# A change to a kernel

A Trainium2 kernel in Tile. Each change is traced through the code before it is run; then its result is given, and at the end why.

## The reference

~~~python
import numpy as np
import jax
import jax.numpy as jnp
def _softmax(x, axis=-1):
    return jax.nn.softmax(x, axis=axis)
def _gelu(x):
    return jax.nn.gelu(x, approximate=True)
def _silu(x):
    return jax.nn.silu(x)
def _sigmoid(x):
    return jax.nn.sigmoid(x)
def _layernorm(x, axis=-1, eps=1e-05):
    m = jnp.mean(x, axis=axis, keepdims=True)
    v = jnp.var(x, axis=axis, keepdims=True)
    return (x - m) / jnp.sqrt(v + eps)
def _scatter_add(tgt, idx, src, axis=0):
    return tgt.at[idx].add(src)
def _segment_sum(src, seg, n):
    return jax.ops.segment_sum(src, seg, n)
kernel_name = 'mk_gnn_preln_d2_gnn_r8_844b83'
def setup_inputs(seed: int=0):
    np.random.seed(seed)
    _w = jnp.asarray
    def _rec_inputs():
        import jax
        import jax.numpy as jnp
        _gk = jax.random.key(seed)
        x = -0.0002117 + 1 * jax.random.normal(jax.random.fold_in(_gk, 1), (6250, 512), jnp.float32)
        src = jax.random.randint(jax.random.fold_in(_gk, 2), (100000,), 0, 6250, jnp.int32)
        dst = jnp.minimum((6250 * jax.random.uniform(jax.random.fold_in(_gk, 3), (100000,)) ** 2.0).astype(jnp.int32), 49999)
        _o = jnp.argsort(dst, stable=True)
        src = src[_o]
        dst = dst[_o]
        edge_attr_8 = jax.random.uniform(jax.random.fold_in(_gk, 13), (100000, 8), jnp.float32, 0.0, 1)
        return (x, src, dst, edge_attr_8)
    x, src, dst, edge_attr_8 = _rec_inputs()
    def _L0_gnn_setup():
        import jax, jax.numpy as jnp
        import numpy as np
        N = 6250
        E = 100000
        IN_DIM = 512
        OUT_DIM = 64
        NUM_HEADS = 8
        NEG_SLOPE = 0.2
        key = jax.random.key(seed)
        ks = jax.random.split(key, 8)
        feat = jax.random.normal(ks[0], (N, IN_DIM), dtype=jnp.float32)
        dist = jax.random.uniform(ks[1], (E, NUM_HEADS), dtype=jnp.float32)
        src = jax.random.randint(ks[2], (E,), 0, N, dtype=jnp.int32)
        dst = jax.random.randint(ks[3], (E,), 0, N, dtype=jnp.int32)
        W = jax.random.normal(ks[4], (NUM_HEADS * OUT_DIM, IN_DIM), dtype=jnp.float32) / np.sqrt(IN_DIM)
        b = jax.random.normal(ks[5], (NUM_HEADS * OUT_DIM,), dtype=jnp.float32) * 0.01
        w_att_src = jax.random.normal(ks[6], (NUM_HEADS, OUT_DIM), dtype=jnp.float32)
        w_att_dst = jax.random.normal(ks[7], (NUM_HEADS, OUT_DIM), dtype=jnp.float32)
        return {'feat': feat, 'dist': dist, 'src': src, 'dst': dst, 'W': W, 'b': b, 'w_att_src': w_att_src, 'w_att_dst': w_att_dst}
    _L0_gnn_all = _L0_gnn_setup()
    _L0_gnn_in = {k: v for k, v in _L0_gnn_all.items() if k in ('W', 'b', 'w_att_src', 'w_att_dst')}
    del _L0_gnn_all
    def _L1_gnn_setup():
        import jax, jax.numpy as jnp
        import numpy as np
        N_NODES = 1250
        N_EDGES = 20000
        IN_DIM = 512
        OUT_DIM = 512
        LN_EPS = 1e-05
        key = jax.random.key(seed)
        k_x, k_src, k_ws, k_wn = jax.random.split(key, 4)
        x = jax.random.normal(k_x, (N_NODES, IN_DIM), dtype=jnp.float32)
        edge_src = jax.random.randint(k_src, (N_EDGES,), 0, N_NODES, dtype=jnp.int32)
        edge_dst = jnp.repeat(jnp.arange(N_NODES, dtype=jnp.int32), N_EDGES // N_NODES)
        deg = jnp.full((N_NODES,), float(N_EDGES // N_NODES), dtype=jnp.float32)
        scale = 1.0 / np.sqrt(IN_DIM)
        W_self = jax.random.normal(k_ws, (OUT_DIM, IN_DIM), dtype=jnp.float32) * scale
        W_neigh = jax.random.normal(k_wn, (OUT_DIM, IN_DIM), dtype=jnp.float32) * scale
        bias = jnp.zeros((OUT_DIM,), dtype=jnp.float32)
        gamma = jnp.ones((OUT_DIM,), dtype=jnp.float32)
        beta = jnp.zeros((OUT_DIM,), dtype=jnp.float32)
        return {'x': x, 'edge_src': edge_src, 'edge_dst': edge_dst, 'deg': deg, 'W_self': W_self, 'W_neigh': W_neigh, 'bias': bias, 'gamma': gamma, 'beta': beta}
    _L1_gnn_all = _L1_gnn_setup()
    _L1_gnn_in = {k: v for k, v in _L1_gnn_all.items() if k in ('W_self', 'W_neigh', 'bias', 'gamma', 'beta')}
    del _L1_gnn_all
    return {'x': x, 'src': src, 'dst': dst, 'edge_attr_8': edge_attr_8, 'L0_gnn_W': _L0_gnn_in['W'], 'L0_gnn_b': _L0_gnn_in['b'], 'L0_gnn_w_att_src': _L0_gnn_in['w_att_src'], 'L0_gnn_w_att_dst': _L0_gnn_in['w_att_dst'], 'L1_gnn_W_self': _L1_gnn_in['W_self'], 'L1_gnn_W_neigh': _L1_gnn_in['W_neigh'], 'L1_gnn_bias': _L1_gnn_in['bias'], 'L1_gnn_gamma': _L1_gnn_in['gamma'], 'L1_gnn_beta': _L1_gnn_in['beta']}
def reference(x, src, dst, edge_attr_8, L0_gnn_W, L0_gnn_b, L0_gnn_w_att_src, L0_gnn_w_att_dst, L1_gnn_W_self, L1_gnn_W_neigh, L1_gnn_bias, L1_gnn_gamma, L1_gnn_beta):
    import jax
    import jax.numpy as jnp
    def _L0_gnn_ref(feat, dist, src, dst, W, b, w_att_src, w_att_dst):
        import jax, jax.numpy as jnp
        import numpy as np
        N = 6250
        E = 100000
        IN_DIM = 512
        OUT_DIM = 64
        NUM_HEADS = 8
        NEG_SLOPE = 0.2
        h = jax.nn.leaky_relu(feat @ W.T + b, negative_slope=NEG_SLOPE)
        h = h.reshape(N, NUM_HEADS, OUT_DIM)
        e_src = jnp.sum(h * w_att_src, axis=-1)
        e_dst = jnp.sum(h * w_att_dst, axis=-1)
        e = jax.nn.leaky_relu(e_src[src] + e_dst[dst], negative_slope=NEG_SLOPE)
        m = jax.ops.segment_max(e, dst, num_segments=N)
        ex = jnp.exp(e - m[dst])
        s = jax.ops.segment_sum(ex, dst, num_segments=N)
        a = ex / s[dst] * dist
        msg = h[src] * a[:, :, None]
        out = jax.ops.segment_sum(msg, dst, num_segments=N)
        return out.reshape(N, NUM_HEADS * OUT_DIM)
    def _L1_gnn_ref(x, edge_src, edge_dst, deg, W_self, W_neigh, bias, gamma, beta):
        import jax, jax.numpy as jnp
        import numpy as np
        N_NODES = 1250
        N_EDGES = 20000
        IN_DIM = 512
        OUT_DIM = 512
        LN_EPS = 1e-05
        n = x.shape[0]
        h_self = jnp.einsum('nd,od->no', x, W_self)
        neigh_sum = jax.ops.segment_sum(x[edge_src], edge_dst, num_segments=n)
        neigh_mean = neigh_sum / jnp.maximum(deg, 1.0)[:, None]
        h_neigh = jnp.einsum('nd,od->no', neigh_mean, W_neigh)
        h = h_self + h_neigh + bias
        mu = jnp.mean(h, axis=-1, keepdims=True)
        var = jnp.mean(jnp.square(h - mu), axis=-1, keepdims=True)
        h = (h - mu) * jax.lax.rsqrt(var + LN_EPS)
        return h * gamma + beta
    deg = jnp.maximum(jax.ops.segment_sum(jnp.ones(dst.shape, jnp.float32), dst, num_segments=6250), 1.0)
    h = jnp.maximum(_layernorm(x, axis=-1), 0.0)
    x = x + _L0_gnn_ref(h, edge_attr_8, src, dst, L0_gnn_W, L0_gnn_b, L0_gnn_w_att_src, L0_gnn_w_att_dst)
    h = jnp.maximum(_layernorm(x, axis=-1), 0.0)
    x = x + _L1_gnn_ref(h, src, dst, deg, L1_gnn_W_self, L1_gnn_W_neigh, L1_gnn_bias, L1_gnn_gamma, L1_gnn_beta)
    return x
_drawn_inputs = setup_inputs
def setup_inputs(seed=0):
    import zlib
    import numpy as np
    out = dict(_drawn_inputs(seed))
    spreads = {'L1_gnn_bias': (0.0, 0.1), 'L1_gnn_gamma': (1.0, 0.2), 'L1_gnn_beta': (0.0, 0.1)}
    factors = {'L0_gnn_b': 8.0}
    for name, (base, spread) in spreads.items():
        noise = np.random.default_rng([zlib.crc32(name.encode()), seed]).standard_normal(out[name].shape)
        drawn = base * np.exp(spread * noise) if base else spread * noise
        out[name] = jnp.asarray(drawn.astype(out[name].dtype))
    for name, factor in factors.items():
        out[name] = (out[name] * factor).astype(out[name].dtype)
    return out
~~~

## The kernel

This version passes the check below. Parts that the changes do not touch are left out, as marked.

~~~python
from contextlib import ExitStack
import concourse.bass as bass
import concourse.tile as tile
from concourse import mybir
from concourse.bass import ds
from concourse._compat import with_exitstack
FT = mybir.dt.float32
FR = mybir.dt.float32r
I32 = mybir.dt.int32
AF = mybir.ActivationFunctionType
OP = mybir.AluOpType
AX = mybir.AxisListType
N, D, E, H = 6250, 512, 100000, 8
# ... lines 14 to 16 left out
NQ = 4
NL = 196
ES = NL * 128
T = 3
NW = 66
M = 64
LA = 2
NB = 4
KR = 9
# ... lines 26 to 33 left out
AW = 521
GRP = (4, 2, 1, 1)
CH = 10
# ... lines 37 to 39 left out
def gnn_kernel(ctx, tc, x, srcp, dstp, attrp, wt0, b0, wsrc, wdst, wts, wtn, bias1, gamma1, beta1, out):
    nc = tc.nc
    V, A, G, S, P = nc.vector, nc.scalar, nc.gpsimd, nc.sync, nc.tensor
# ... lines 43 to 51 left out
    h1_d = dram("h1_d", [NP, D])
# ... lines 53 to 55 left out
    def bank(tag, bufs=1):
        if tag == "m":
            m_[0] ^= 1
            tag, bufs = ("b", "f")[m_[0]], 1
        return ps.tile([128, 512], FT, name="ps_" + tag, tag=tag, bufs=bufs)
# ... lines 61 to 133 left out
    def load_weight(tmp, w, name, eng=A):
        raw = tmp.tile([128, 4, D], FT, name=name + "_raw", bufs=1)
# ... lines 136 to 138 left out
    def split_weight(keep, raw, name, engs=(V, V, V, V)):
        hi = keep.tile([128, 4, D], FR, name=name + "_whi")
        lo = keep.tile([128, 4, D], FR, name=name + "_wlo")
        for k in range(4):
            A.activation(hi[:, k], raw[:, k], AF.Copy)
            engs[k].tensor_tensor(out=lo[:, k], in0=raw[:, k], in1=hi[:, k].bitcast(FT), op=OP.subtract)
        return hi, lo
    def rstd_of(pool, var, width, name, dest=None, n=None):
        n = n or width
        v, y, t_ = (pool.tile([128, width], FT, name=name + "_" + c)[:, 0:n] for c in "vyt")
        V.scalar_tensor_tensor(v, var, 1.0, epsc.to_broadcast([128, n]), op0=OP.mult, op1=OP.add)
        yield
        yield from root_of(v, y, t_, dest)
        return y if dest is None else dest
    def root_of(v, y, t_, dest=None):
        A.activation(y, v, AF.Ln)
        A.activation(y, y, AF.Exp, scale=-0.5)
# ... lines 156 to 160 left out
        V.scalar_tensor_tensor(y if dest is None else dest, t_, 1.5, y, op0=OP.add, op1=OP.mult)
# ... lines 162 to 165 left out
    rpos = con.tile([128, KR], FT, name="rpos")
# ... lines 167 to 174 left out
    dpool = pro.enter_context(tc.tile_pool(name="dpool", bufs=2))
    tmp = pro.enter_context(tc.tile_pool(name="tmp", bufs=1))
# ... lines 177 to 181 left out
    def load_x(g):
        n, t0 = sizes[g], first[g]
        xg[g] = dpool.tile([128, 5, D], FT, name="xg", bufs=4)
# ... lines 185 to 194 left out
    ip = pro.enter_context(tc.tile_pool(name="ip", bufs=1))
    bqi = ip.tile([128, 3], I32, name="bqi")
    S.dma_start(bqi, bass.AP(tensor=dstp.tensor, offset=dstp.offset + 1 + E // 4, ap=[[0, 128], [E // 4, 3]]),
                allow_slow_non_contiguous=True)
# ... lines 199 to 210 left out
    def i_convert():
        A.activation(dnf, dn, AF.Copy)
        yield
        A.activation(dpf, dp, AF.Copy)
# ... lines 215 to 230 left out
    def i_starts():
        yield
        yield
        p = bank("s")
        P.matmul(p[:, 0:4], ones, cnt, start=True, stop=True)
# ... lines 236 to 252 left out
    def attr_load(c):
        nt = min(CH * T, NL - c * CH * T)
        AN[c] = attrs[0:NQ * CH * T]
        for q in range(NQ):
            S.dma_start(attrs[q * nt:(q + 1) * nt, :],
                        attrp[ds(sreg[q] + c * CH * T * 128, nt * 128), :].rearrange("(t e) h -> t (e h)", e=128))
# ... lines 259 to 264 left out
    def i_float():
        for a_, b_ in ((dnnf, dnn), (snf, sn), (dppf, dpp)):
            for q in range(0, NQ, 2):
                A.activation(a_[:, q:q + 2], b_[:, q:q + 2], AF.Copy)
                yield
    dstt = ip.tile([128, NQ, NL], FT, name="dstt")
    def i_turn(srcs, dest, f):
        p = bank("z")
        pv = p[:, 0:392].rearrange("p (q t) -> p q t", q=4)
        for q in range(NQ):
            P.transpose(pv[:, q], srcs[:, q, f], ident[0:98, 0:98])
        A.activation(dest[:, :, f * 98:f * 98 + 98], pv, AF.Copy)
        yield
    def i_pen():
# ... lines 279 to 284 left out
        for q in range(NQ):
            for f in range(2):
                S.dma_start(pen_d[q * H:q * H + H, f * ES // 2:(f + 1) * ES // 2].rearrange("h (p e) -> p h e", e=128),
                            pen[:, q, None, f].to_broadcast([98, H, 128]))
# ... lines 289 to 295 left out
    def i_base():
        V.tensor_copy(dfr, dstt[0:1, :, 0:NL:T])
        V.tensor_scalar(bmx, bhi[0:1, :], -float(M), 0.0, op0=OP.add, op1=OP.max)
        V.tensor_tensor(out=br, in0=dfr, in1=bmx.unsqueeze(2).to_broadcast([1, NQ, NW]), op=OP.min)
# ... lines 300 to 307 left out
    def i_spread():
        for row, dest in ((br, bbs), (dfr, dfb)):
            p = bank("z")
            pv = p[:, 0:NQ * NW]
            P.matmul(pv, ones[0:1, :], row.rearrange("p q w -> p (q w)"), start=True, stop=True)
            yield
            V.tensor_copy(dest.rearrange("p q w -> p (q w)"), pv)
            yield
    def i_rel():
        w = NW - 1
        for q in range(NQ):
            p_, q2 = divmod(q, 2)
            G.tensor_tensor(out=dsr[:, 0:w, p_, :, q2], in0=dstt[:, q, 0:w * T].rearrange("p (w j) -> p w j", j=T),
                            in1=bbs[:, q, 0:w].unsqueeze(2).to_broadcast([128, w, T]), op=OP.subtract)
            G.tensor_tensor(out=dsr[:, w, p_, 0:1, q2], in0=dstt[:, q, w * T:w * T + 1], in1=bbs[:, q, w:w + 1],
                            op=OP.subtract)
            yield
    def i_shift():
        for q in range(NQ):
            p_, q2 = divmod(q, 2)
            r = slice(64 * q2, 64 * q2 + 64)
            V.tensor_tensor(out=shp[r, p_, 1:NW], in0=bbs[r, q, 1:NW], in1=bbs[r, q, 0:NW - 1], op=OP.subtract)
        yield
        rf = ip.tile([128, KR - 1], FT, name="rf")
        rm = ip.tile([128, KR - 1], FT, name="rm")
        V.memset(rpos, 0.0)
        rp = rpos[:, 1:KR]
        for q in range(NQ):
            V.tensor_tensor(out=rf, in0=dfb[:, q, 1:KR], in1=bbs[:, q, 0:KR - 1], op=OP.subtract)
# ... lines 337 to 342 left out
    R = 64
    sl = {}
    def i_slot1():
        G.iota(sl_at, pattern=[[SB, 10], [1, SA_]], base=S0, channel_multiplier=0, allow_small_or_imprecise_dtypes=True)
        G.iota(spare, pattern=[[0, 16], [1, 8]], base=SPARE, channel_multiplier=0, allow_small_or_imprecise_dtypes=True)
# ... lines 348 to 382 left out
    def i_slot2():
        p = bank("s")
        P.transpose(p[0:R, 0:R], sl["key"].to_broadcast([R, R]), ident[0:R, 0:R])
# ... lines 386 to 392 left out
        p2 = bank("z")
        P.matmul(p2[0:R, 0:2], pm, sl["rk"], start=True, stop=True)
# ... lines 395 to 402 left out
    def i_slot3():
        p = bank("s")
        P.transpose(p[0:R, 0:R], sl["u"].to_broadcast([R, R]), ident[0:R, 0:R])
# ... lines 406 to 414 left out
        oh = ip.tile([R, 128], FT, name="oh_s")
        V.tensor_scalar(oh, iota[0:R, 0:128], tcol, None, op0=OP.is_equal)
        r50 = ip.tile([R, 2], FT, name="r50")
        V.scalar_tensor_tensor(oh2, oh, 1.0, spare[0:R], op0=OP.mult, op1=OP.mult, accum_out=r50[:, 1:2])
# ... lines 419 to 421 left out
        p2 = bank("z")
        P.matmul(p2[0:1, 0:128], r50[:, 0:1], oh, start=True, stop=True)
# ... lines 424 to 428 left out
    def i_flag():
        f = ip.tile([1, 8], FT, name="fl")
        n = NW - 1 - KR
# ... lines 432 to 437 left out
        V.tensor_tensor(out=wn, in0=wn, in1=b1.unsqueeze(2).to_broadcast([1, NQ, NW]), op=OP.min)
# ... lines 439 to 456 left out
        e1 = dstt[0:1, :, KR * T + LA:(NW - 1) * T:T]
        V.tensor_tensor(out=wn[:, :, 0:n], in0=e1, in1=b1.unsqueeze(2).to_broadcast([1, NQ, n]), op=OP.is_le)
        V.tensor_tensor(out=br[:, :, 0:n], in0=e1, in1=dfr[:, :, KR:NW - 1], op=OP.is_equal)
# ... lines 460 to 480 left out
    def stats(t):
# ... lines 482 to 486 left out
        if by_act(t):
            junk = dpool.tile([128, D], FT, name="junk_a", bufs=1)
            A.activation(junk, xg[g][:, i], AF.Copy, scale=-1.0 / D, accum_out=av[:, i, 0:1])
            A.activation(junk, xg[g][:, i], AF.Square, bias=av[:, i, 0:1], accum_out=av[:, i, 1:2])
# ... lines 491 to 496 left out
    def scales(g):
# ... lines 498 to 500 left out
        parts = [(mv[:, 0:sp], slice(0, sp), 1.0, -1.0)] + ([(av[:, sp:n], slice(sp, n), 1.0 / D, 1.0)] if sp < n else [])
        for m, c, f, _ in parts:
            V.scalar_tensor_tensor(v[:, c], m[:, :, 1], f, epsc.to_broadcast([128, m.shape[1]]), op0=OP.mult, op1=OP.add)
# ... lines 504 to 509 left out
    def product(pt, hi, lo, whi_, wlo_, last, stop=False):
        for k in range(4):
            for a_, w_ in ((hi, whi_), (hi, wlo_), (lo, whi_)):
                P.matmul(pt, a_[:, k], w_[:, k], start=not last[0], stop=stop and k == 3 and w_ is whi_ and a_ is lo)
                last[0] = True
    def norm(t):
        g, i = where[t]
        st["hn", t] = hn = dpool.tile([128, D], FT, name="hn")
        A.activation(hn, xg[g][:, i], AF.Identity, scale=rsg[g][:, i:i + 1], bias=nbg[g][:, i:i + 1])
    def turn(t):
        hn = st.pop(("hn", t))
        pt = bank("tb"[t % 2])
        for k in range(4):
            P.transpose(pt[:, k * 128:k * 128 + 128], hn[:, k * 128:k * 128 + 128], ident)
        hi = dpool.tile([128, 4, 128], FR, name="hi", bufs=4)
        A.activation(hi.rearrange("p k n -> p (k n)"), pt, AF.Relu)
        lo = dpool.tile([128, 4, 128], FR, name="lo", bufs=4)
# ... lines 527 to 529 left out
    def multiply(t):
# ... lines 531 to 534 left out
        P.matmul(pm, ones_r, brow0, start=False, stop=True)
        st["pm", t] = pm
    def mult(t):
        pm = st.pop(("pm", t))
        raw = dpool.tile([128, D], FT, name="raw")
        A.activation(raw, pm, AF.Copy)
        hr = dpool.tile([128, RW + H], FT, name="hr", bufs=5)
        V.scalar_tensor_tensor(hr[:, 0:D], pm, 0.2, raw, op0=OP.mult, op1=OP.max)
        pr = dpool.tile([128, 2, D], FT, name="pr", bufs=3)
        if t < NT - 2:
            G.tensor_tensor(out=pr, in0=hr[:, None, 0:D].to_broadcast([128, 2, D]), in1=watt, op=OP.mult)
            st["pr", t] = (pr, hr)
            return
        for a, (dest, c) in enumerate(((h0_d, slice(0, RW)), (ed_d, slice(RW, RW + H)))):
# ... lines 549 to 620 left out
    cb = bank("c")
# ... lines 622 to 624 left out
    kp = ctx.enter_context(tc.tile_pool(name="kp", bufs=1))
    keep = kp.tile([128, LATES + 1, D], FT, name="keep")
    lay0 = ExitStack()
    gp = lay0.enter_context(tc.tile_pool(name="gp", bufs=1))
    penb = [gp.tile([NQ * H, T * 128 + 1], FT, name=f"penb{i}") for i in range(4)]
    gbuf = gp.tile([128, NB, NQ, T, RW], FT, name="gbuf")
    lp = lay0.enter_context(tc.tile_pool(name="lp", bufs=2))
    GT, ES_, OHs, OHTs, PEN, AT, ZP, E_, PB, ET, MF, MR, NX, EX, AA, WS, WC, CS, FP, FD, RS, F9, SA, AP_ = ({} for _ in range(24))
    breg = {}
    def njof(k):
        return T if k < NW - 1 else 1
    def base(k, q):
        k -= k % GRP[q]
        if (k, q) not in breg:
            breg[k, q] = S.value_load(btab[0:1, q, k:k + 1], min_val=0, max_val=N - M)
        return breg[k, q]
    def gather(k):
        GT[k] = g_ = gbuf[:, k % NB]
        tiles = [(q, j) for q, j in TILES if j < njof(k)]
        if k >= NW - 3:
            tiles.sort(key=lambda t: t[1])
        for q, j in tiles:
            c = k * T + j
            G.indirect_dma_start(out=g_[:, q, j, :], out_offset=None, in_=h0_d,
                                 in_offset=bass.IndirectOffsetOnAxis(ap=idx[:, q, c:c + 1], axis=0))
    def attr_turn(k, h):
        c, kk = divmod(k, CH)
        if kk == CH - 3 + h // 4 and (k < 0 or (c + 1) * CH < NW):
            c += 1
            nt = min(CH * T, NL - c * CH * T)
            if h == 0:
# ... lines 656 to 662 stand in the diff
                AN.pop(c)
    def attr_copy(k, h):
        if h in AP_:
            pv = AP_.pop(h)
            A.activation(AT[k // CH + 1][:, h:h + 4, 0:pv.shape[2]], pv, AF.Copy)
    def ed_tile(k, p):
        return edb[k // GRP[1] % 3 if p == 0 else 3 + k % 3]
    def load_edges(k):
        n = njof(k) * 128
        for p in (1, 0):
            if p == 0 and k % GRP[1]:
                continue
            eb = ed_tile(k, p)
            for q2 in range(2):
                S.dma_start(eb[64 * q2:64 * q2 + 64, (2 * p + q2) * H:(2 * p + q2 + 1) * H], ed_d[ds(base(k, 2 * p + q2), M), :])
        PEN[k] = pn = penb[k % 4]
        S.dma_start(pn[:, 0:n + 1], pen_d[:, k * T * 128:k * T * 128 + n + 1])
    def onehot(k, bufs=5):
        nj = njof(k)
        OHs[k] = oh = lp.tile([128, 2, T, 2, M], FT, name="oh", bufs=bufs)
        if nj == T:
            V.tensor_tensor(out=oh.rearrange("p a j b n -> p (a j b) n"),
                            in0=c_iota[:, None, :].to_broadcast([128, 4 * T, M]),
                            in1=dsr[:, k].rearrange("p a j b -> p (a j b)").unsqueeze(2).to_broadcast([128, 4 * T, M]),
                            op=OP.is_equal)
        else:
            for p in range(2):
                V.tensor_tensor(out=oh[:, p, 0], in0=c_iota[:, None, :].to_broadcast([128, 2, M]),
                                in1=dsr[:, k, p, 0, :].unsqueeze(2).to_broadcast([128, 2, M]), op=OP.is_equal)
    def carry_sel(k, dt=FT):
        CS[k] = cs = lp.tile([128, 2, 128], dt, name="cs")
        V.tensor_tensor(out=cs, in0=c_kj[:, None, :].to_broadcast([128, 2, 128]),
                        in1=shp[:, :, k:k + 1].to_broadcast([128, 2, 128]), op=OP.is_equal)
    def front_turn(k, p):
        if p == 0:
            OHTs[k] = lp.tile([128, 2, T * 128], FT, name="oht")
        FP[k, p] = pt = bank("t")
        for j in range(njof(k)):
            P.transpose(pt[:, j * 128:j * 128 + 128], OHs[k][:, p, j].rearrange("e b n -> e (b n)"), ident)
    def front_copy(k, p):
        n = njof(k) * 128
        A.activation(OHTs[k][:, p, 0:n], FP.pop((k, p))[:, 0:n], AF.Copy)
    def front_dst(k):
        n = njof(k) * 128
        oht = OHTs.pop(k)
        ZP[k] = z = bank("z")
        for p in range(2):
            P.matmul(z[0:NQ * H, 0:n], ed_tile(k, p), oht[:, p, 0:n], start=(p == 0), stop=False, skip_group_check=True)
    def parts(k, i):
        return range(0, min(LA, njof(k))) if i == 0 else range(LA, njof(k))
    def soft_src(k, i):
        for j in parts(k, i):
            P.matmul(ZP[k][0:NQ * H, j * 128:j * 128 + 128], ES_[k, i][:, j - i * LA], ident, start=False, stop=True,
                     skip_group_check=True)
        ES_.pop((k, i), None)
    def soft_pick(k, i):
        js = parts(k, i)
        if js:
            ES_[k, i] = es = lp.tile([128, (LA, T - LA)[i], NQ * H], FT, name=f"es{i}")
            A.activation(es[:, 0:len(js)].rearrange("p j (q h) -> p j q h", q=NQ),
                         GT[k][:, :, js[0]:js[-1] + 1, D:RW].rearrange("p q j h -> p j q h"), AF.Copy)
    def soft_copy(k):
        n = njof(k) * 128
        E_[k] = e = lp.tile([NQ * H, T * 128], FT, name="e")
        A.activation(e[:, 0:n], ZP[k][0:NQ * H, 0:n], AF.Copy)
    def max_before(k):
        n = njof(k) * 128
# ... lines 730 to 732 left out
    def max_ahead(k):
        n = min(LA, njof(k)) * 128
        NX[k] = nx = lp.tile([NQ * H, LA * 128], FT, name="nx", bufs=1)
        V.tensor_tensor_scan(nx[:, n - 1::-1], PEN[k][:, n:0:-1], ZP[k][0:NQ * H, n - 1::-1], ms[0:NQ * H], op0=OP.add,
                             op1=OP.max)
    def max_all(k):
        n = njof(k) * 128
        MR[k] = mr = lp.tile([NQ * H, T * 128], FT, name="mr")
        V.tensor_tensor_scan(mr[:, n - 1::-1], PEN.pop(k)[:, n:0:-1], MF[k][:, n - 1::-1],
                             NX.pop(k + 1)[:, 0:1] if k + 1 < NW else ms[0:NQ * H], op0=OP.add, op1=OP.max)
        MF.pop(k - 1, None)
        MR.pop(k - 2, None)
    def soft_turn(k, i):
        if i == 0:
            PB[k] = bank("b")
        pb = PB[k][:, 0:2 * T * NQ * H].rearrange("p (i j c) -> p i j c", i=2, j=T)
        src = (E_, MR)[i][k]
        for j in range(njof(k)):
            P.transpose(pb[:, i, j], src[:, j * 128:j * 128 + 128], ident[0:NQ * H, 0:NQ * H])
    def soft_back(k):
        ET[k] = t_ = lp.tile([128, 2, T * NQ * H], FT, name="et")
        w = njof(k) * NQ * H
        A.activation(t_[:, :, 0:w], PB[k][:, 0:2 * T * NQ * H].rearrange("p (i w) -> p i w", i=2)[:, :, 0:w], AF.Copy)
        E_.pop(k)
    def leaky(k):
        w = njof(k) * NQ * H
# ... lines 759 to 761 left out
    def soft_sub(k):
        e, m = (ET[k][:, i, 0:njof(k) * NQ * H] for i in range(2))
        V.tensor_tensor(out=e, in0=e, in1=m, op=OP.subtract)
    def soft_exp(k):
        nj = njof(k)
        EX[k] = ex = exs[k % 2]
        e = ET.pop(k)[:, 0].rearrange("p (j q h) -> p j q h", j=T, q=NQ)
        A.activation(ex[:, 0:nj, :, 0:H], e[:, 0:nj], AF.Exp)
    def weigh(k):
        nj = njof(k)
        AA[k] = aa = c_aa[:, k % 2 * 96:k % 2 * 96 + 96].rearrange("p (j q h) -> p j q h", j=T, q=NQ)
        c, kk = divmod(k, CH)
        nt = min(CH * T, NL - c * CH * T)
        at = AT[c][:, :, 0:NQ * nt].rearrange("p h (q t) -> p t q h", q=NQ)
        V.tensor_tensor(out=aa[:, 0:nj], in0=EX[k][:, 0:nj, :, 0:H], in1=at[:, kk * T:kk * T + nj], op=OP.mult)
        if nj == T:
            A2[k] = a2 = lp.tile([128, T, NQ, H], FT, name="aa")
            j0 = 0 if k in IDLE else T - 1
            V.tensor_copy(a2[:, j0:T], aa[:, j0:T])
    def fac_leaky(k):
        FD[k] = fd = lp.tile([NQ * H, 4], FT, name="fd")
        for i, c in enumerate((MR[k - 1][:, T * 128 - 1:T * 128], MR[k][:, 0:1])):
            V.scalar_tensor_tensor(fd[:, i:i + 1], c, 0.2, c, op0=OP.mult, op1=OP.max)
    def fac_sub(k):
        fd = FD[k]
        V.tensor_scalar(fd[:, 2:3], fd[:, 0:1], fd[:, 1:2], 0.0, op0=OP.subtract, op1=OP.min)
    def fac_exp(k):
        A.activation(FD[k][:, 3:4], FD[k][:, 2:3], AF.Exp)
    def fac_rows(k):
        RS[k] = rs = lp.tile([NQ * H, 256], FT, name="rsel", bufs=1)
        V.tensor_scalar(rs, iota[0:NQ * H], rpos[0:NQ * H, k:k + 1], None, op0=OP.is_equal)
    def fac_diag(k):
        V.tensor_scalar(rhsf[k % 2][0:NQ * H, 0:H], diag[0:NQ * H, 0:H], FD.pop(k)[:, 3:4], None, op0=OP.mult)
    def fac_spread(k):
        FP[k] = pv = bank("b")[:, 0:32].rearrange("p (a c) -> p a c", a=2)[:, :, 0:H + 1]
        rs = RS.pop(k)
        for p in range(2):
# ... lines 799 to 805 stand in the diff
        V.tensor_tensor(out=f9[:, :, 0:H + 1], in0=FP.pop(k), in1=f9[:, :, H + 1:H + 2].to_broadcast([128, 2, H + 1]),
                        op=OP.add)
    def rescale(k):
        f9 = F9.pop(k)
        WC[k] = wc = lp.tile([128, 2, AW], FT, name="wc", bufs=1)
        ws = WS[k - 1]
        V.tensor_tensor(out=wc[:, :, 0:D].rearrange("p a (h d) -> p a h d", h=H),
                        in0=ws[:, :, 0:D].rearrange("p a (h d) -> p a h d", h=H),
                        in1=f9[:, :, 0:H].unsqueeze(3).to_broadcast([128, 2, H, D // H]), op=OP.mult)
        V.tensor_tensor(out=wc[:, :, D:AW], in0=ws[:, :, D:AW], in1=f9[:, :, 0:H + 1], op=OP.mult)
    BK, SV, A2 = {}, {}, {}
    IDLE = (NW - 3, NW - 2)
    def message(k, p, i):
        if i < njof(k) - (njof(k) == T and not (p and k in IDLE)):
            eng = G if p and i and k in IDLE else V
            q = slice(2 * p, 2 * p + 2)
            x4 = GT[k][:, q, i, 0:D].rearrange("p b (h d) -> p b h d", h=H)
            eng.tensor_tensor(out=x4, in0=x4, in1=(AA if eng is V else A2)[k][:, i, q].unsqueeze(3).to_broadcast([128, 2, H, D // H]),
                              op=OP.mult)
    def message_part(k):
        if njof(k) == T:
            x3 = GT[k][:, 0, T - 1, 0:D // 2].rearrange("p (h d) -> p h d", d=D // H)
            V.tensor_tensor(out=x3, in0=x3, in1=AA[k][:, T - 1, 0, 0:H // 2].unsqueeze(2).to_broadcast([128, H // 2, D // H]),
                            op=OP.mult)
    def message_act(k, p, i):
        if njof(k) == T and p and k in IDLE:
            if i == 0:
                message(k, p, T - 1)
        elif njof(k) == T:
            q2, h0 = divmod(4 * i, H)
            for h in range(h0, h0 + 4):
                x_ = GT[k][:, 2 * p + q2, T - 1, h * 64:h * 64 + 64]
                A.activation(x_, x_, AF.Copy, scale=A2[k][:, T - 1, 2 * p + q2, h:h + 1])
# ... lines 839 to 863 stand in the diff
    def evac(k, p):
        w, sv = BK.pop((k, p)), SV[k]
        if p == 0:
# ... lines 867 to 873 stand in the diff
    acc_st = {}
    def store(k, p, acc, width):
        for q2 in range(2):
            q = 2 * p + q2
            if k % GRP[q] == GRP[q] - 1 or k == NW - 1:
                i_ = S.dma_start(acc[ds(base(k, q), M), :], WS[k][64 * q2:64 * q2 + 64, p, 0:width])
                for qq in range(q):
                    if (k, qq) in acc_st:
# ... lines 882 to 889 stand in the diff
            for o in others:
                tc.declare_no_dep(i_.ins, o.ins, reason="rows of another slot")
            others.append(i_)
            S.nop()
    def slot_load(s, r=None):
        if r is None:
            r = S.value_load(tab[0:1, s:s + 1], min_val=0, max_val=NP - 128)
        sa = lp.tile([128, AW], FT, name="sa0")
        S.dma_start(sa, acc0_d[ds(r, 128), :])
        sx = lp.tile([128, D], FT, name="sx", bufs=3) if s + 1 != LATE[0] else keep[:, LATES]
        S.dma_start(sx, x[ds(r, 128), :])
        SA[s] = (r, sa, sx)
    def residual(s, sa, sx, engs=(V, V)):
        sa3 = sa[:, 0:D].rearrange("p (h d) -> p h d", h=H)
        rec = slc[:, s, 0:H]
        if engs[0] is V:
            rec = c_rec[:, 0:H]
            V.tensor_copy(rec, slc[:, s, 0:H])
        engs[0].tensor_tensor(out=sa3, in0=sa3, in1=rec.unsqueeze(2).to_broadcast([128, H, D // H]), op=OP.mult)
        yield
        engs[1].tensor_tensor(out=sx, in0=sx, in1=sa[:, 0:D], op=OP.add)
        yield
    def slot_run(s, engs=(V, V)):
        r, sa, sx = SA.pop(s)
        V.tensor_scalar(slc[:, s, 0:H + 1], sa[:, D:AW], 1.0, None, op0=OP.max)
        yield
        V.reciprocal(slc[:, s, 0:H + 1], slc[:, s, 0:H + 1])
        yield
        yield from residual(s, sa, sx, engs)
        s6 = lp.tile([128, 6], FT, name="s6_0")
        V.bn_stats(s6, sx)
        yield
        mv = lp.tile([128, 2], FT, name="mv_0")
        V.bn_aggr(mv, s6)
        yield
        y = yield from rstd_of(lp, mv[:, 1:2], 1, "s0", slc[:, s, 9:10])
        V.scalar_tensor_tensor(slc[:, s, 10:11], mv[:, 0:1], -1.0, y, op0=OP.mult, op1=OP.mult)
        yield
        A.activation(sx, sx, AF.Relu, scale=y, bias=slc[:, s, 10:11])
        if s + 1 == LATE[0]:
            DONE.append((r, sx))
        else:
            S.dma_start(h1_d[ds(r, 128), :], sx)
# ... lines 933 to 943 stand in the diff
            f(k, *a)
    def later(f, end=NW):
        return lambda k, *a: f(k, *a) if 0 < k < end else None
    def evac1(k):
        evac(k, 1)
        for p in range(2):
            store(k, p, acc0_d, AW)
    def evac0(k):
        evac(k, 0)
    tail = len(SLOT)
    def slot(w):
# ... lines 955 to 988 stand in the diff
            if name[0:2] == "AT":
                (attr_copy if name[3:] else attr_turn)(k, 4 * int(name[2]))
            elif name == "S":
                step(sl_)
            elif name == "L":
                step(last)
            else:
                d, f, *a = STEPS[name]
                when(k + d, f, *a)
        if NW - 6 < k <= NW - 2:
# ... lines 999 to 1006 stand in the diff
    run(last)
    for r, hs in DONE:
        S.dma_start(h1_d[ds(r, 128), :], hs)
    DONE.clear()
    lmv = lp.tile([128, LATES, 2], FT, name="lmv", bufs=1)
    LHALF = (range(0, 4), range(4, LATES))
    def late_part(i):
        return slc[:, LATE[i[0]]:LATE[i[-1]] + 1]
    def late_ones(i):
        c = late_part(i)[:, :, 0:H + 1]
        V.tensor_scalar(c, late_sa[:, i[0]:i[-1] + 1, D:AW], 1.0, None, op0=OP.max)
        V.reciprocal(c, c)
    def late_mult(i):
        sa = late_sa[:, i]
        if i % 3 == 2:
            for h in range(H):
                c = slice(h * 64, h * 64 + 64)
                A.activation(sa[:, c], sa[:, c], AF.Copy, scale=slc[:, LATE[i], h:h + 1])
        else:
            step(residual(LATE[i], sa, keep[:, i], (G, G)))
# ... lines 1027 to 1036 left out
    def late_relu(i):
        sa, c = late_sa[:, i], slc[:, LATE[i]]
        A.activation(sa[:, 0:D], keep[:, i], AF.Relu, scale=c[:, 9:10], bias=c[:, 10:11])
        apart(S.dma_start(h1_d[ds(ROW[LATE[i]], 128), :], sa[:, 0:D]), LATE[i], late0)
# ... lines 1041 to 1074 left out
    def gather1(k):
        for p in range(2):
            GT[k, p] = g_ = g1.tile([128, 2, T, D], FT, name="g")
            for j in range(njof(k)):
                for q2 in range(2):
                    c = k * T + j
                    G.indirect_dma_start(out=g_[:, q2, j, :], out_offset=None, in_=h1_d[0:NT * 128, :],
                                         in_offset=bass.IndirectOffsetOnAxis(ap=idx[:, 2 * p + q2, c:c + 1], axis=0))
    lay1 = ExitStack()
    wp1 = ctx.enter_context(tc.tile_pool(name="wp1", bufs=1))
    g1 = lay1.enter_context(tc.tile_pool(name="gp1", bufs=5))
    own1 = wp1.tile([128, LATES, D], FT, name="own1")
    small = lay1.enter_context(tc.tile_pool(name="small1", bufs=5))
    with tc.tile_pool(name="raw1", bufs=1) as tmp:
# ... lines 1089 to 1098 left out
    lp = lay1.enter_context(tc.tile_pool(name="lp1", bufs=2))
    WS.clear()
    HL = {}
    s_ = [0]
    def bank_s():
        s_[0] = (s_[0] + 1) % 3
        return bank("s") if s_[0] == 0 else bank("w", 2)
    def add_up1(k, p, j):
        if j >= njof(k):
            return
        if j == 0:
            BK[p] = bank_s()
        for q2 in range(2):
            P.matmul(BK[p][64 * q2:64 * q2 + 64, :], OHs[k][:, p, j, q2], GT[k, p][:, q2, j, :], start=(j == 0),
                     stop=False, skip_group_check=True)
    def finish1(k, p):
        w = BK.pop(p)
        if k:
            for part in HL.pop((k - 1, p)):
                P.matmul(w, CS[k][:, p], part, start=False, stop=True, skip_group_check=True)
        BK[k, p] = w
        GT.pop((k, p))
        if p:
            OHs.pop(k)
            CS.pop(k, None)
    def evac1_(k, p):
        if p == 0:
            WS[k] = lp.tile([128, 2, D], FT, name="ws")
        A.activation(WS[k][:, p], BK.pop((k, p)), AF.Copy)
        store(k, p, acc1_d, D)
        if p:
            WS.pop(k - 2, None)
    def carry_split(k, p):
        hi = lp.tile([128, D], FR, name=f"chi{p}", bufs=1)
        lo = lp.tile([128, D], FR, name=f"clo{p}", bufs=1)
        V.tensor_copy(hi, WS[k][:, p])
        V.tensor_tensor(out=lo, in0=WS[k][:, p], in1=hi.bitcast(FT), op=OP.subtract)
        HL[k, p] = (hi, lo)
    def slot1_load(s, r=None):
        if r is None:
# ... lines 1139 to 1141 left out
        sx = lp.tile([128, D], FT, name="sx1", bufs=4)
# ... lines 1143 to 1150 left out
    def own_place(s):
        n = s - LATE[0]
        return own1[:, n] if n >= 0 else keep[:, LATES] if n == -1 else attrs[:, (n + 3) * D:(n + 4) * D]
    def own_run(s):
# ... lines 1155 to 1161 left out
        pm = bank("m", 2)
        product(pm, hi, lo, wsh, wsl, [False])
        P.matmul(pm, ones_r, rows1, start=False, stop=True)
# ... lines 1165 to 1167 left out
        A.activation(own, pm, AF.Copy)
        yield
    def parts_of(i):
        return [lp.tile([128, 4, 128], FR, name=f"{n_}{i}", bufs=1) for n_ in ("hi", "lo")]
    def turn_on(src, tag):
        pt = bank(tag)
        for k in range(4):
            P.transpose(pt[:, k * 128:k * 128 + 128], src[:, k * 128:k * 128 + 128], ident)
        return pt
    def halves(pt, hi, lo):
        A.activation(hi.rearrange("p k n -> p (k n)"), pt, AF.Copy)
        V.tensor_tensor(out=lo.rearrange("p k n -> p (k n)"), in0=pt, in1=hi.rearrange("p k n -> p (k n)").bitcast(FT),
                        op=OP.subtract)
    def slot1_pre(s):
# ... lines 1182 to 1188 left out
        A.activation(hs, sx, AF.Relu, scale=slc[:, s, 9:10], bias=slc[:, s, 10:11])
# ... lines 1190 to 1196 left out
    def slot1_mean(s):
        sa = SA[s][3]
        if s not in OWN:
            A.activation(sa, sa, AF.Copy, scale=slc[:, s, 8:9])
    def slot1_run(s):
        r, hs, sx, sa = SA.pop(s)
        pts, parts = [], []
        for src, tag in ((hs, "t"), (sa, "z")):
            if src is not None:
# ... lines 1206 to 1211 left out
        pm = bank("m", 2)
# ... lines 1213 to 1217 left out
        if s not in OWN:
            P.matmul(pm, ones_r, rows1, start=False, stop=True)
# ... lines 1220 to 1235 left out
        A.activation(o, pm, AF.Identity, scale=y, bias=nb)
        eng = G if LATE[0] - 2 <= s < LATE[0] else V
# ... lines 1238 to 1247 left out
    NLATE = len(LATE)
# ... lines 1249 to 1255 left out
    def late_sums(i):
        s = LATE[i]
# ... lines 1258 to 1262 left out
    def late_turn(i):
        v = LT[i]
        v["hi"], v["lo"] = parts_of(i % 2)
        v["pt"] = pt = bank("tz"[i % 2])
        for k in range(4):
            P.transpose(pt[:, k * 128:k * 128 + 128], v["y"][:, k * 128:k * 128 + 128], ident)
        A.activation(v["hi"].rearrange("p k n -> p (k n)"), pt, AF.Copy)
# ... lines 1270 to 1273 left out
    def late_product(i):
        v = LT[i]
        v["pm"] = bank("w", 2)
        product(v["pm"], v["hi"], v["lo"], wnh, wnl, [False], True)
    lmv, lrs, lnb = (small.tile([128, NLATE, c], FT, name=n_, bufs=1) for n_, c in (("lmv", 2), ("lrs", 1), ("lnb", 1)))
# ... lines 1279 to 1285 left out
    def late_scales(g):
        c = slice(g[0], g[-1] + 1)
        yield from rstd_of(small, lmv[:, c, 1], NLATE, "lt", lrs[:, c, 0], n=len(g))
        V.scalar_tensor_tensor(lnb[:, c, 0], lmv[:, c, 0], -1.0, lrs[:, c, 0], op0=OP.mult, op1=OP.mult)
    def late_norm(i):
        v = LT[i]
        A.activation(v["y"], v["y"], AF.Identity, scale=lrs[:, i], bias=lnb[:, i])
# ... lines 1293 to 1302 left out
    for k in range(5):
        for q in range(NQ):
            base(k, q)
    def at(w, f):
        if slot(w) is not None:
            return f(slot(w))
        return none()
    free = [k for k in range(1, NW) if slot(k - 2) is None]
    own_at = dict(zip(free, [*LATE, *range(NS - LATES - 3, NS - LATES)]))
    def early(w, f):
        return at(w, f) if slot(w) not in LATE else none()
    last, ends = none(), none()
    for k in range(-1, NW - 1):
# ... lines 1316 to 1318 left out
        sl_ = own_run(own_at[k]) if k in own_at else early(k - 2, slot1_run)
        pre = early(k, slot1_pre)
        when(k - 1, evac1_, 0)
        early(k - 2, slot1_mean)
        step(sl_)
        when(k, add_up1, 0, 0)
        step(ends)
        when(k - 1, carry_split, 0)
        step(last)
        step(ends)
        when(k, add_up1, 0, 1)
        step(ends)
        when(k + 1, onehot, 3)
# ... lines 1332 to 1334 left out
        when(k, add_up1, 0, 2)
        step(ends)
        when(k, finish1, 0)
        step(sl_)
        run(ends)
        put_out()
        when(k - 1, evac1_, 1)
        early(k - 1, slot1_sums)
        when(k, add_up1, 1, 0)
        when(k - 1, carry_split, 1)
        when(k + 1, carry_sel, FR)
        when(k, add_up1, 1, 1)
        when(k, add_up1, 1, 2)
        step(sl_)
        run(pre)
        when(k, finish1, 1)
# ... lines 1351 to 1353 left out
        last, ends = sl_, last
        if k >= 0:
            when(k + 3, gather1)
    k = NW - 1
    sl_ = early(k - 2, slot1_run)
# ... lines 1359 to 1371 left out
    step(sl_)
    step(last)
    step(sl_)
    step(last)
    step(sl_)
# ... lines 1377 to 1379 left out
    step(sl_)
    step(sl_)
    for i in range(-1, NLATE + 2):
        late(late_turn, i + 1)
        g = [t_ for t_ in TOGETHER if t_[-1] == i - 2]
        sc = late_scales(g[0]) if g else none()
# ... lines 1386 to 1393 left out
        if i < 2:
            for _ in range(0 if i < 0 else 9):
                step(sl_)
# ... lines 1397 to 1405 left out
    lp = ctx.enter_context(tc.tile_pool(name="lp2", bufs=2))
    fv = nc.values_load(flag[0:1, 0:1], min_val=0, max_val=1)
    with tc.If(fv > 0):
        NE = -(-E // 128)
        mx_d = dram("mx_d", [NT * 128, H])
        rows = lp.tile([128, AW], FT, name="grow", bufs=1)
        V.memset(rows, 0.0)
        low = lp.tile([128, H], FT, name="glow", bufs=1)
# ... lines 1414 to 1423 left out
        def ends(r):
# ... lines 1425 to 1430 left out
            pt = bank("t")
            P.transpose(pt[:, 0:128], df.to_broadcast([128, 128]), ident)
# ... lines 1433 to 1443 left out
        def add_rows(acc, ix, eq, src, width):
            cur = lp.tile([128, AW], FT, name="gcur")
            fetch(cur[:, 0:width], acc, ix[:, 1:2])
            w = bank("w", 2)
            P.matmul(w, eq, src[:, 0:D], start=True, stop=True)
            V.tensor_tensor(out=cur[:, 0:D], in0=cur[:, 0:D], in1=w, op=OP.add)
            if width > D:
                w2 = bank("s")
                P.matmul(w2[:, 0:width - D], eq, src[:, D:width], start=True, stop=True)
                V.tensor_tensor(out=cur[:, D:width], in0=cur[:, D:width], in1=w2[:, 0:width - D], op=OP.add)
            put(acc, ix[:, 1:2], cur[:, 0:width])
        with tc.For_i(0, NE * 128, 128) as r:
# ... lines 1456 to 1461 left out
            for h in range(H):
                pz = bank("z")
                P.transpose(pz[:, 0:128], e[:, h:h + 1].to_broadcast([128, 128]), ident)
# ... lines 1465 to 1470 left out
        with tc.For_i(0, NE * 128, 128) as r:
# ... lines 1472 to 1476 left out
            ms_ = lp.tile([128, AW], FT, name="gms")
            A.activation(ms_[:, D:D + H], e, AF.Exp)
            V.memset(ms_[:, D + H:AW], 1.0)
# ... lines 1480 to 1482 left out
            V.tensor_tensor(out=ms_[:, 0:D].rearrange("p (h d) -> p h d", h=H),
                            in0=hg[:, 0:D].rearrange("p (h d) -> p h d", h=H),
                            in1=ga.unsqueeze(2).to_broadcast([128, H, D // H]), op=OP.mult)
            add_rows(acc0_d, ix, eq, ms_, AW)
        with tc.For_i(0, NT * 128, 128) as r:
            slot_load(NS, r)
            run(slot_run(NS))
# ... lines 1490 to 1494 left out
        with tc.For_i(0, NT * 128, 128) as r:
            slot_load(NS, r)
            run(slot_run(NS))
# ... lines 1498 to 1529 left out
~~~

## The check

Each version is built for the chip and then run in the instruction-level simulator with its race detector on. The run must end, and the outputs must be finite and agree with the reference within bounds. A version can fail by a data race, a semaphore race, a deadlock, NaN or inf, wrong values, a read of memory that it has not written, or a refusal by the build. The simulator fills memory that was never written with NaN and refuses most reads of bytes that still belong to an earlier tile. Tile gives a tile its slot at its first write; tiles of one tag take their slots in the order in which the code first writes them, while other ready work may be reordered; a deadlock over slots is found when the kernel is built.

## Change 1, to the kernel above

~~~diff
--- before.py
+++ after.py
@@ -656,7 +656,7 @@
                 AT[c] = lp.tile([128, H, NQ * CH * T], FT, name="at")
                 AT.pop(c - 2, None)
             av = AN[c].rearrange("t (e h) -> t h e", h=H)
-            AP_[h] = pv = bank("sf"[(k - 1) % 2])[:, 0:4 * NQ * nt].rearrange("p (h t) -> p h t", h=4)
+            AP_[h] = pv = bank("sf"[k % 2])[:, 0:4 * NQ * nt].rearrange("p (h t) -> p h t", h=4)
             for i in range(4):
                 P.transpose(pv[:, i], av[0:NQ * nt, h + i], ident[0:NQ * nt, 0:NQ * nt])
             if h:
@@ -799,7 +799,7 @@
             P.matmul(pv[:, p], rs[:, p * 128:p * 128 + 128], rhsf[k % 2][0:NQ * H], start=(p == 0), stop=True,
                      skip_group_check=True)
     def fac_rest(k):
-        F9[k] = f9 = lp.tile([128, 2, H + 2], FT, name="f9")
+        F9[k] = f9 = lp.tile([128, 2, H + 2], FT, name="f9", bufs=3)
         V.tensor_scalar(f9[:, :, H + 1], FP[k][:, :, H], -1.0, 1.0, op0=OP.mult, op1=OP.add)
     def fac_all(k):
         f9 = F9[k]
@@ -839,25 +839,26 @@
     def add_up(k, p, j):
         if j >= njof(k):
             return
-        oh, ex, g_ = OHs[k], EX[k], GT[k]
+        oh, g_ = OHs[k], GT[k]
         if j == 0:
             BK[p] = bank("w", 2)
-            if p == 0:
-                SV[k] = bank("sf"[k % 2])[:, 0:32].rearrange("p (a c) -> p a c", a=2)[:, :, 0:H + 1]
-        w, sv = BK[p], SV[k]
+        w = BK[p]
         for q2 in range(2):
             r = slice(64 * q2, 64 * q2 + 64)
             P.matmul(w[r, :], oh[:, p, j, q2], g_[:, 2 * p + q2, j, 0:D], start=(j == 0), stop=False, skip_group_check=True)
-        for q2 in range(2):
-            r = slice(64 * q2, 64 * q2 + 64)
-            P.matmul(sv[r, p], oh[:, p, j, q2], ex[:, j, 2 * p + q2], start=(j == 0 and p == 0), stop=False,
-                     skip_group_check=True)
+    def add_ones(k):
+        oh, ex = OHs[k], EX[k]
+        SV[k] = sv = bank("sf"[k % 2])[:, 0:64].rearrange("p (a b c) -> p a b c", a=2, b=2)[:, :, :, 0:H + 1]
+        for p in range(2):
+            for j in range(njof(k)):
+                P.matmul(sv[:, p], oh[:, p, j].rearrange("e b n -> e (b n)"), ex[:, j, 2 * p:2 * p + 2], start=(j == 0 and p == 0),
+                         stop=False, skip_group_check=True)
     def finish(k, p):
         w, sv = BK.pop(p), SV[k]
         if k:
             c = WC[k] if k < KR else WS[k - 1]
             P.matmul(w, CS[k][:, p], c[:, p, 0:D], start=False, stop=True, skip_group_check=True)
-            P.matmul(sv[:, p], CS[k][:, p], c[:, p, D:AW], start=False, stop=True, skip_group_check=True)
+            P.matmul(sv[:, p], CS[k][:, p], c[:, p, None, D:AW].to_broadcast([128, 2, H + 1]), start=False, stop=True, skip_group_check=True)
         BK[k, p] = w
         if p:
             GT.pop(k)
@@ -867,7 +868,9 @@
             WS[k] = lp.tile([128, 2, AW], FT, name="ws")
         A.activation(WS[k][:, p, 0:D], w, AF.Copy)
         if p:
-            A.activation(WS[k][:, :, D:AW], sv, AF.Copy)
+            for q2 in range(2):
+                r = slice(64 * q2, 64 * q2 + 64)
+                A.activation(WS[k][r, :, D:AW], sv[r, :, q2], AF.Copy)
             for d_ in (OHs, EX, AA, A2, SV, WC, CS):
                 d_.pop(k, None)
             WS.pop(k - 2, None)
@@ -882,8 +885,8 @@
                         tc.declare_no_dep(i_.ins, acc_st[k, qq].ins, reason="rows of another stream")
                 acc_st[k, q] = i_
                 S.nop()
-            if k + 5 < NW:
-                base(k + 5, q)
+            if k + 6 < NW:
+                base(k + 6, q)
     late0, late1, DONE = [], [], []
     def apart(i_, s, others):
         if s in LATE:
@@ -933,11 +936,11 @@
     def none():
         return iter(())
     TILES = [(int(t[0]), int(t[1])) for t in """
-    10 01 11 20 00 21 12 22 02 32 30 31
+    00 10 01 11 20 30 02 12 21 31 22 32
     """.split()]
     for q in range(NQ):
         base(0, q)
-    for k in range(NB - 1):
+    for k in range(NB):
         gather(k)
     def when(k, f, *a):
         if 0 <= k < NW:
@@ -955,34 +958,34 @@
         return (SLOT.get(w) if w < NW else tail + w - NW if w - NW < TS else None) if w >= 0 else None
     LATE = list(range(NS - LATES, NS))
     STEPS = dict(
-        FT0=(4, front_turn, 0), FT0c=(4, front_copy, 0), FT1=(3, front_turn, 1), FT1c=(3, front_copy, 1),
-        FD=(3, front_dst), ECa=(3, soft_pick, 0), SSa=(3, soft_src, 0), ECb=(2, soft_pick, 1), SSb=(2, soft_src, 1), EZ=(2, soft_copy), SCF=(2, max_before), NX=(2, max_ahead),
+        FT0=(3, front_turn, 0), FT0c=(3, front_copy, 0), FT1=(3, front_turn, 1), FT1c=(3, front_copy, 1),
+        FD=(3, front_dst), ECa=(2, soft_pick, 0), SSa=(2, soft_src, 0), ECb=(2, soft_pick, 1), SSb=(2, soft_src, 1), EZ=(2, soft_copy), SCF=(2, max_before), NX=(2, max_ahead),
         SCR=(1, max_all), TE=(1, soft_turn, 0), TM=(1, soft_turn, 1), CM=(1, soft_back), LM=(1, leaky),
         SUB=(1, soft_sub), EXP=(1, soft_exp), AA=(1, weigh),
         FL=(1, later(fac_leaky, KR)), FDf=(1, later(fac_sub, KR)), FX=(1, later(fac_exp, KR)), RS=(1, later(fac_rows, KR)),
         RH=(1, later(fac_diag, KR)), PF=(1, later(fac_spread, KR)), F9a=(1, later(fac_rest, KR)), F9b=(1, later(fac_all, KR)),
-        RESC=(0, later(rescale, KR)), D0c=(0, message_part), D0a=(0, message, 0, 0), D0b=(0, message, 0, 1), D1a=(0, message, 1, 0),
+        RESC=(-1, later(rescale, KR)), D0c=(0, message_part), D0a=(0, message, 0, 0), D0b=(0, message, 0, 1), D1a=(0, message, 1, 0),
         D1b=(0, message, 1, 1),
-        A00=(0, add_up, 0, 0), A01=(0, add_up, 0, 1), A02=(0, add_up, 0, 2),
-        A10=(0, add_up, 1, 0), A11=(0, add_up, 1, 1), A12=(0, add_up, 1, 2), C0=(0, finish, 0), C1=(0, finish, 1),
-        EV0=(0, evac0), EV1=(-1, evac1), OH=(4, onehot), CS=(0, later(carry_sel)))
+        SV=(-1, add_ones), A00=(-1, add_up, 0, 0), A01=(-1, add_up, 0, 1), A02=(-1, add_up, 0, 2),
+        A10=(-1, add_up, 1, 0), A11=(-1, add_up, 1, 1), A12=(-1, add_up, 1, 2), C0=(-1, finish, 0), C1=(-1, finish, 1),
+        EV0=(-1, evac0), EV1=(-2, evac1), OH=(3, onehot), CS=(-1, later(carry_sel)))
     STEPS.update({f"H{p}{i}": (0, message_act, p, i) for p in range(2) for i in range(4) if p or i})
     ORDER = """
-    FT1 D0a S H02 S S D1a H10 A00 D0b H01 TE S H11 S NX S EV1 SCR A01 S TM FL D0c RS OH H03 S CS ECb SSb A10 FDf FT1c
-    FX H12 CM D1b RESC L A02 C0 RH AT0 EZ LM H13 SCF SUB EXP AT0c AT1 EV0 S A11 S PF FT0 F9a S ECa AT1c F9b S A12 AA
-    FT0c S FD SSa C1
+    D0a OH ECa S SV H02 EV1 H01 SSa ECb A00 D1a NX S RESC SSb SCR TE FT0 FT0c S A10 H10 D0b A01 TM S FL EZ SCF D0c RS
+    CM H03 S CS A11 FDf FX H11 LM D1b L SUB RH AT0 FT1 FT1c H12 EXP A02 S C0 PF EV0 AT0c AT1 F9a S A12 H13 AT1c F9b AA
+    S FD C1
     """.split()
     def late_x(i):
         ROW[LATE[i]] = r = S.value_load(tab[0:1, LATE[i]:LATE[i] + 1], min_val=0, max_val=NP - 128)
         S.dma_start(keep[:, i], x[ds(r, 128), :])
     last = none()
     ROW = {}
-    for k in range(-4, NW + 1):
-        sl_ = slot_run(slot(k - 3)) if slot(k - 3) is not None and slot(k - 3) not in LATE else none()
+    for k in range(-4, NW + 2):
+        sl_ = slot_run(slot(k - 4)) if slot(k - 4) is not None and slot(k - 4) not in LATE else none()
         c, kk = divmod(k, CH)
         when(k + 4, load_edges)
-        if slot(k - 2) is not None and slot(k - 2) not in LATE:
-            slot_load(slot(k - 2))
+        if slot(k - 3) is not None and slot(k - 3) not in LATE:
+            slot_load(slot(k - 3))
         if kk == CH - 6 and 0 <= k and (c + 1) * CH < NW:
             attr_load(c + 1)
         for name in ORDER:
@@ -999,8 +1002,8 @@
             for i in range(2 * (k - NW + 5), min(2 * (k - NW + 6), LATES)):
                 late_x(i)
         last = sl_
-        if k >= -1:
-            when(k + NB, gather)
+        if k >= 1:
+            when(k + NB - 1, gather)
     late_sa = gbuf[:, (NW - 4) % NB].rearrange("p q j r -> p (q j r)")[:, 0:LATES * AW].rearrange("p (i c) -> p i c", c=AW)
     for i, s_ in enumerate(LATE):
         S.dma_start(late_sa[:, i], acc0_d[ds(ROW[s_], 128), :])
~~~

### Trace

1. The hunks in order.
   - `attr_turn` takes its bank from `"sf"[k % 2]` instead of `(k - 1) % 2`.
   - `f9` gets `bufs=3`.
   - `add_up` loses its `sv` matmuls. `add_ones(k)` does them into an `sf` bank as `[128, 2, 2, 9]`, 64 columns.
   - `finish` broadcasts the carry tail over the two blocks.
   - `evac` copies `sv` back in two halves of 64 partitions.
   - `store` asks for `base(k + 6)`.
   - `TILES` is reordered, and `NB` gathers are issued up front instead of `NB - 1`.
   - `STEPS` moves the accumulate stages to -1 and EV1 to -2, and OH, FT0 and ECa one trip later. `ORDER` is new.
   - The loop runs to `NW + 1`. Slots are loaded from `k - 3` and run from `k - 4`. `gather(k + 3)` is issued from k = 1.

2. Gather slots. `gbuf[:, k % NB]` with NB = 4 is filled for windows 0..3 first. At the end of trip 1 `gather(4)` writes slot 0; `finish(0, 1)` is C1 at -1, the last name of trip 1. In a middle trip 20, `gather(23)` writes slot 3, which held window 19, finished by C1 in trip 20. The last is `gather(65)` in trip 62. `soft_pick(it + 2)` in trip 2 needs window 4, gathered in trip 1. The ring closes.

3. One-hots. Trip it writes `OHs[it + 3]` with `bufs=5`. The slot it takes held window it-2, last read by A12 in trip it-1. FT0, FT1 and FD of it+3 all follow OH in the same trip, so every producer comes first.

4. The `sf` banks. In trip 17, SV allocates bank `(17-1)%2 = 0` for window 16. EV1 reads `SV[15]` in bank 1 and frees it. AT0 (kk = 7) then takes `17 % 2 = 1`, after EV1, and AT0c empties it before AT1 uses a bank. In trip 18, SV for window 17 takes bank 1, and AT1's work (h = 4, kk = 8) takes bank 0, freed by EV1 of window 16. No bank waits on itself.

5. The start flag in `add_ones`: does the second p clear the first? `start=(j == 0 and p == 0)` clears the bank's bits over all 128 rows once. p = 1 then finds clear bits in its own 18 columns and overwrites, as the Trainium skill's PSUM page states for a matmul without `first_mm`. Each output `[128, 2, 9]` matches its `ex[:, j, 2p:2p+2]`. The cross blocks (rows of one stream, columns of the other) are finite and never copied out: `sv[r, :, q2]` takes only the matching block. The broadcast carry adds the same nine values to both blocks, and the wanted one is right.

6. `exs[k % 2]`. Trip it reads window it-1 in SV and writes it+1, the same parity, in EXP. SV stands before EXP, so the write waits for the read. `AA` and `A2` of it are read in trip it and replaced two windows on. Both close.

7. Carry. RESC in trip it reads `WS[it - 2]`, completed by EV1, which precedes RESC in `ORDER`, and `F9[it - 1]`, before F9a allocates another. `WC` with one buffer was last read by C1 in trip it-1. `WS[it - 1]` at EV0 takes the slot of window it-3, whose store and carry readers lie in trip it-1. CS precedes C0. Banks `w`: EV1 frees one before A10 and EV0 of the earlier trip freed the other before A00. Banks `b` and `z`: TE to LM, then PF to F9b; FD comes after NX, EZ and SCF. All close.

8. Slot loads against stores. `slot_load(slot(k - 3))` at the top of trip k follows EV1 of trip k-1, which stored window k-3. The last trip, NW+1, asks for `slot(NW - 2)`, the same last window as before. The order is kept.

9. Does every `slot_run` generator reach its end? It is advanced only by "S" (`step(sl_)`) in its own trip and by "L" (`step(last)`) in the next, after which `last = sl_` replaces it. Only the final one gets `run(last)`. Is `step` one advance? Its body is left out, but `late_mult` uses `step(residual(...))` as the counterpart of a lone multiply in its other branch, and `residual` yields right after that multiply, so one advance is what the code relies on.

10. The supply. Old `ORDER`: S after D0a, two after H02, then after TE, H11, NX, A01, H03, EV0, A11, F9a, F9b, FT0c: 13, plus one L: 14. New `ORDER`: S after ECa, NX, FT0c, TM, H03, A02, F9a, AA: 8, plus one L: 9.

11. The demand of `slot_run`. Advance 1 is the max, 2 the reciprocal, 3 and 4 the two parts of `residual`, 5 `bn_stats`, 6 `bn_aggr`, 7 the `v` of `rstd_of`. Then `yield from root_of(...)`. Were `root_of` without a yield, advance 8 would reach the `slc[:, s, 10:11]` write and advance 9 the Relu and `S.dma_start(h1_d[...], sx)`. But `yield from` over that function needs a generator, so its left-out lines hold at least one yield, and the Relu and store need advance 10 or later. The old 14 admits up to five yields there; the new 9 admits none.

12. Following it: a slot run in trip k gets 8 advances there and one at L in trip k + 1, then `last` is replaced at the end of trip k + 1. Its Relu and its store to `h1_d` are never emitted. This holds for every non-late slot except one still held after the final trip. The `DONE.append` sits in the same tail. No other printed line of the normal path writes those `h1_d` rows; the general path stands under `tc.If(fv > 0)`.

13. What reads them: `gather1` fetches rows of `h1_d` by source index, random over all nodes, in layer 1, and `add_up1` multiplies them by one-hots. Never-written DRAM is NaN in the simulator, and a zero of the one-hot times NaN is still NaN. The `slc` column 10 read by `slot1_pre` may be missing too, depending on the hidden yields.

14. Weighing. The rotation of buffers, banks and carries closes. The starved slot generator is certain on every schedule, since it is settled while the kernel is traced. The likely sign is NaN out of unwritten `h1_d` rows reaching the layer-1 sums; a report as a read of unwritten memory is second. The residual doubt is the unseen `step` and `root_of`.

Verdict before the run: it produces NaN or inf (chance of passing: 12 in 100).

### Result

The version produced NaN or inf.

~~~text
NonfiniteError: h1_d has 59904 nan elements, 91.40625% of the runs that the gather moves
~~~

## Trying a fix

Steps 10 to 12 found this fault: nine advances leave `slot_run` before its `h1_d` store. The message fits: 59904 elements are 117 rows of D = 512, and 117 of 128 rows are the stated 91.40625%, one indirect gather of `gather1`. The held generator must be finished at "L".

~~~diff
--- before.py
+++ after.py
@@ -995,5 +995,5 @@
                 step(sl_)
             elif name == "L":
-                step(last)
+                run(last)
             else:
                 d, f, *a = STEPS[name]
~~~

"L" stands once in `ORDER` and precedes `last = sl_`, so every generator is now exhausted one trip after it starts, whatever number of yields `root_of` holds. The next slot has had only five advances there, so at most two generators hold the two-buffer tiles, and `sx` has three. The loads, stores and banks keep their places. The doubt is a wrong value or race that the NaN hid in the moved windows or the split `sv`. Chance of passing: 88 in 100.

The patched version passed the check.

The pass confirms that generators finished at `L` are enough: the patch cures the fault and keeps every hunk of the change. It gives up the stepwise spread of each tail, which is now emitted in one go. More `S` in `ORDER` would also mend it. A generator started in the last trip ends at the `run(last)` after the loop, not one trip later. The body of `run` is left out. The patched version was not run on a chip.

## Why change 1 failed

A generator emits only what its advances reach, and what is left when the last variable that holds it is replaced is never emitted; the rule comes from the code. The 14 advances of the old `ORDER`, 13 `S` and one `L`, protected the store before the change. A run on a chip would go wrong too: the same instructions are missing there, so layer 1 would read whatever HBM held (not run).

The trace in hindsight. The forecast was right, and by the real cause. Steps 9 to 12 decided it, and both totals of advances hold when recounted. Steps 9 and 11 rested on left-out lines: `step` was inferred from `late_mult`, and the yield in `root_of` from `yield from`. The result bears both out in effect, since with no hidden yield 9 advances would have reached the store. Step 13's doubt about column 10 of `slc` stays open for the failing version; the patched version runs the generator to its end.

To carry over. When a change rewrites a hand-made schedule that steps a generator, count the advances it still gets before the last variable that holds it is replaced. Its last instruction is emitted only if they are at least one more than the yields that stand before that instruction.
